# A change to a kernel

A Trainium2 kernel in raw Bass. Each change is traced through the code before it is run; then its result is given, and at the end why.

## The inputs

From the reference program:

~~~python
kernel_name = 'mk_prb_d4_jaxref_r8_e63c30'
~~~

The reference program's inputs, by name, type and shape:

~~~text
L0_attn_x: float32 [4, 1024, 128]
L0_attn_W: float32 [128, 128]
L0_attn_bias: float32 [128]
L0_ffn_W_r: float32 [128, 128]
L0_ffn_W_k: float32 [128, 128]
L0_ffn_W_v: float32 [128, 128]
L0_ffn_mu_r: float32 [128]
L0_ffn_mu_k: float32 [128]
L1_attn_qkv: float32 [128, 3, 16, 64]
L1_attn_out_w: float32 [16, 64, 128]
L1_attn_rpe_bias: float32 [16, 256]
L1_ffn_gate_w: float32 [128, 8]
L1_ffn_gate_b: float32 [8]
L1_ffn_w1: float32 [8, 128, 512]
L1_ffn_b1: float32 [8, 512]
L1_ffn_w2: float32 [8, 512, 128]
L1_ffn_b2: float32 [8, 128]
L1_ffn_ln_g: float32 [128]
L1_ffn_ln_b: float32 [128]
L2_attn_Wq: float32 [128, 128]
L2_attn_Wk: float32 [128, 128]
L2_attn_Wv: float32 [128, 128]
L2_attn_Wo: float32 [128, 128]
L2_ffn_router_w: float32 [128, 8]
L2_ffn_router_b: float32 [8]
L2_ffn_w1: float32 [8, 128, 512]
L2_ffn_b1: float32 [8, 512]
L2_ffn_w2: float32 [8, 512, 128]
L2_ffn_b2: float32 [8, 128]
L2_ffn_ow1: float32 [128, 512]
L2_ffn_ob1: float32 [512]
L2_ffn_ow2: float32 [512, 128]
L2_ffn_ob2: float32 [128]
L3_attn_conv_w: float32 [128, 1, 3]
L3_attn_maa_x: float32 [128]
L3_attn_maa_w: float32 [128]
L3_attn_maa_k: float32 [128]
L3_attn_maa_v: float32 [128]
L3_attn_maa_r: float32 [128]
L3_attn_maa_g: float32 [128]
L3_attn_maa_w1: float32 [128, 160]
L3_attn_maa_w2: float32 [5, 32, 128]
L3_attn_time_decay: float32 [128]
L3_attn_decay_w1: float32 [128, 64]
L3_attn_decay_w2: float32 [64, 128]
L3_attn_Wr: float32 [128, 128]
L3_attn_Wk: float32 [128, 128]
L3_attn_Wv: float32 [128, 128]
L3_attn_Wg: float32 [128, 128]
L3_attn_Wo: float32 [128, 128]
L3_attn_ln_w: float32 [128]
L3_attn_ln_b: float32 [128]
L3_attn_gate_w: float32 [128, 128]
L3_attn_gate_b: float32 [128]
L3_ffn_W_r: float32 [128, 128]
L3_ffn_W_k: float32 [128, 128]
L3_ffn_W_v: float32 [128, 128]
L3_ffn_mu_r: float32 [128]
L3_ffn_mu_k: float32 [128]
~~~

## The kernel

This version passes the check below. Parts that the changes do not touch are left out, as marked.

~~~python
import concourse.bass as bass
from concourse import mybir
from contextlib import ExitStack
import numpy as np
F32 = mybir.dt.float32
BF16 = mybir.dt.bfloat16
U32 = mybir.dt.uint32
I32 = mybir.dt.int32
ALU = mybir.AluOpType
ACT = mybir.ActivationFunctionType
AX = mybir.AxisListType
P = 128
B, T = 4, 1024
# ... lines 14 to 16 left out
CH = 512
# ... lines 18 to 23 left out
    def sb(self, name, shape, dt=F32):
        return self.ctx.enter_context(self.nc.sbuf_tensor(f"{self.tag}_{name}", shape, dt))
    def ps(self, name, shape=(P, CH), dt=F32):
        return self.ctx.enter_context(self.nc.psum_tensor(f"{self.tag}_{name}", list(shape), dt))
    def sem(self, name):
        s = self.nc.alloc_semaphore(f"{self.tag}_{name}")
        self.sems.append(s)
        return s
# ... lines 32 to 35 left out
def load_columns(sp, sem, dst, src, lo=0, hi=None):
    hi = hi or src.shape[1]
    cuts = list(range(lo, hi, 2048)) + [hi]
# ... lines 39 to 42 left out
    ph = Phase(nc, "init")
    loaded, made = ph.sem("loaded"), ph.sem("made")
    small_in, blank, scanned, filled, cut = (ph.sem(n) for n in ("smallin", "blank", "scanned", "filled", "cut"))
    K = P - 1
    H, S = 16, 256
# ... lines 48 to 84 left out
            dve.tensor_tensor_scan(t1[:, K:K + S], G["WA"][0:H, rpe[0]:rpe[0] + S], zero[:, 0:S], 0.0, ALU.add,
                                   ALU.add).then_inc(scanned, 1)
            dve.tensor_scalar(t2, dist, G["WA"][0:H, slopes[0]:slopes[0] + 1], None, ALU.mult).then_inc(cut, 1)
# ... lines 88 to 107 left out
    ph = Phase(nc, tag)
    X, XNT = G["X"], G["XNT"]
    stats = ph.sb("stats", [P, NT, 6])
    mean, half, sq, m2, var, sd, rstd = (ph.sb(n, [P, NT]) for n in ("mean", "half", "sq", "m2", "var", "sd", "rstd"))
# ... lines 112 to 146 left out
            def scaled(h):
                dve.wait_ge(rstd_done, h + 1)
                for c in range(h * H // CT, (h + 1) * H // CT):
                    for n in range(c * CT, (c + 1) * CT):
                        ins = scale(dve, n)
                    ins.then_inc(xn_dve, 1)
# ... lines 153 to 186 left out
    ph = Phase(nc, tag)
# ... lines 188 to 190 left out
    dx, xr, xk, sig, kr, k2, prod, delta = (ph.sb(n, [P, 2, CH]) for n in ("dx", "xr", "xk", "sig", "kr", "k2", "prod", "delta"))
# ... lines 192 to 199 left out
    dx_done, mixed, rk_done, sig_done, relu_done, k2_done, v_done, prod_done, delta_done, tr_done, x_done, wc_psum, wc_done = (
        ph.sem(n) for n in names)
# ... lines 202 to 206 left out
            def mix(c):
                s = c % 2
                dve.tensor_tensor(dx[:, s, :], tokens(c, 1), tokens(c, 0), ALU.subtract).then_inc(dx_done, 1)
                if c >= 2:
                    dve.wait_ge(rk_done, c - 1)
                dve.wait_ge(dx_done, c + 1)
                dve.scalar_tensor_tensor(xr[:, s, :], dx[:, s, :], mu_r, tokens(c, 0), ALU.mult, ALU.add)
                dve.scalar_tensor_tensor(xk[:, s, :], dx[:, s, :], mu_k, tokens(c, 0), ALU.mult, ALU.add).then_inc(mixed, 1)
# ... lines 215 to 227 left out
            def add(c):
                dve.wait_ge(tr_done, c + 1)
                rows = X[:, c * CT:(c + 1) * CT, :]
                dve.tensor_tensor(rows, rows, pst[c % NV][:, :].rearrange("p (k d) -> p k d", k=CT), ALU.add).then_inc(x_done, 1)
# ... lines 232 to 300 left out
def attention(nc, G, tag, wq_all, wk_all, wv_all, wo_all, tab, scale, w1, w2, trips, sp_extra, pool_extra, join=None):
    ph = Phase(nc, tag)
# ... lines 303 to 330 left out
    pA, pC = ([ph.ps(f"{n}{h}") for h in range(2)] for n in "AC")
    pair = ph.ps("B", (P, HG, CH))
# ... lines 333 to 336 left out
    pP = ph.ps("P")
# ... lines 338 to 341 left out
    t_ps, t_sb_a, t_sb_d, pv_ps, o_sb, y_ps, x_sb = (
        ph.sem(n) for n in ("tps", "tsba", "tsbd", "pvps", "osb", "yps", "xsb"))
# ... lines 344 to 717 left out
            def add(bank, p, j, hook):
                if p < 0:
                    return
                if join:
                    join["settled"](dve, hook)
                dve.wait_ge(y_ps, p * 2 + j + 1)
                b = p % B
                xv = groups(X[:, b * TT:(b + 1) * TT, :].rearrange("p (g k) d -> p g (k d)", g=4), j)
                dve.tensor_tensor(xv, xv, bank[:, :].rearrange("p (g t) -> p g t", g=2), ALU.add).then_inc(x_sb, 1)
# ... lines 727 to 765 left out
    ph = Phase(nc, "a2")
# ... lines 767 to 772 left out
    NS = 3
    mix = G["XR"][:, :, :].rearrange("p a b -> p (a b)").rearrange("p (i t c) -> p i t c", i=IT, t=TT)
# ... lines 775 to 809 left out
    e_ps, e_sb, weighed, o_sb, r_inv = (ph.sem(n) for n in ("eps", "esb", "weighed", "osb", "rinvs"))
# ... lines 811 to 814 left out
        half, first_n, without = (0, 0, OUT1) if n < MAXIMA else (1, MAXIMA, OUT0)
# ... lines 816 to 831 left out
    ring = {}
    def take(*use):
        ring[use] = len(ring)
    def take_pair(it, pair):
        for half in range(2):
# ... lines 837 to 1090 left out
    ph = Phase(nc, "a2o")
    X = G["X"]
    mix = G["XR"][:, :, :].rearrange("p a b -> p (a b)").rearrange("p (i t c) -> p i t c", i=4 * B, t=TT)
    rows = ph.sb("rows", [P, 2, CT, 4, 32])
    mT = ph.sb("mT", [P, 2, CH])
    pT = [ph.ps(f"T{i}") for i in range(2)]
    pY = [ph.ps(f"Y{i}") for i in range(2)]
    r_sb, t_ps, t_sb, y_ps, y_sb = (ph.sem(n) for n in ("rsb", "tps", "tsb", "yps", "ysb"))
# ... lines 1099 to 1146 left out
    ph = Phase(nc, "f1r")
    XNT, XR = G["XNT"], G["XR"]
    E, W, TL = 8, R["width"], R["tiles"]
# ... lines 1150 to 1152 left out
    io, lgt, mx, both, cum, tot, run, pos = (ph.sb(n, wide) for n in ("io", "lgt", "mx", "both", "cum", "tot", "run", "pos"))
# ... lines 1154 to 1160 left out
    count, first = ph.sb("count", [P, E]), ph.sb("first", [P, E])
# ... lines 1162 to 1165 left out
    pL, pC, pD, pE = (ph.ps(n) for n in ("L", "C", "D", "E"))
    const, own, bias_sb, bias_ps, lg_ps, both_sb, cnt_ps, dif_sb, ex_sb = (
        ph.sem(n) for n in ("const", "own", "biassb", "biasps", "lgps", "bothsb", "cntps", "difsb", "exsb"))
    ends_sb, ends_ps, past_sb, eid_ps, rows_out = (
        ph.sem(n) for n in ("endssb", "endsps", "pastsb", "eidps", "rowsout"))
# ... lines 1171 to 1274 left out
def moe_tiles(nc, G, w12, b2, R):
    ph = Phase(nc, "f1t")
    FC, NW = 4, 3
    W, TL = R["width"], R["tiles"]
# ... lines 1279 to 1288 left out
    pY = [ph.ps(f"Y{i}", (P, P)) for i in range(2)]
# ... lines 1290 to 1292 left out
    w_ok, b_ok, x_ps, x_sb, up, gelu, down, sum_sb, y_sb, spread_ps, spread_sb = (
        ph.sem(n) for n in ("wok", "bok", "xps", "xsb", "up", "gelu", "down", "sumsb", "ysb", "spreadps", "spreadsb"))
# ... lines 1295 to 1396 left out
def routing(nc, G, layer):
    W, TL = P + 1, 2 * NT + 8
    def sb(name, shape, dt):
        return layer.enter_context(nc.sbuf_tensor("f1" + name, shape, dt))
# ... lines 1401 to 1403 left out
    R["rows"] = nc.dram_tensor("f1_rows", [N, P], F32).ap()
# ... lines 1405 to 1407 left out
    R["ring_in"] = [nc.alloc_semaphore(f"f1_ringin{n}") for n in range(3)]
    R["sent"] = [nc.alloc_semaphore(f"f1_sent{n}") for n in range(3)]
    return R
def dispatch(R):
    ring, ring_in, sent = R["ring"], R["ring_in"], R["sent"]
# ... lines 1413 to 1425 left out
def collect(G, R, wts, join):
    def fetch(sp):
        G["in2_n"] = load_columns(sp, G["in2"], G["WB"], wts[1])
        join["load"](sp)
    def gather(pool, k):
        c, t = divmod(k, NT)
        place = bass.IndirectOffsetOnAxis(ap=R["slot"][:, c, t:t + 1], axis=0)
        if c == 0:
            pool.indirect_dma_start(out=R["acc"][:, t, :], out_offset=None, in_=R["outs"][:, :], in_offset=place)\
                .then_inc(R["gathered"], 16)
        else:
            if t == 0:
                pool.wait_ge(R["gathered"], 16 * NT)
            pool.indirect_dma_start(out=R["acc"][:, t, :], out_offset=None, in_=R["outs"][:, :], in_offset=place,
                                    compute_op=ALU.add).then_inc(R["joined"], 16)
    return fetch, gather
def moe_join(nc, G, rows, R, free):
# ... lines 1443 to 1450 left out
    mean, half, sq, m2, var, sd, rstd, shift = (carve(NT) for _ in range(8))
# ... lines 1452 to 1464 left out
    def vector(dve, step, x_sb, outputs):
# ... lines 1466 to 1491 left out
        if 0 <= pair < PAIRS and part == 2:
            xv = X[:, 2 * pair:2 * pair + 2, :]
# ... lines 1494 to 1517 left out
def front(nc, G, rw, rb, w1, b1, w2, b2, ow1, ob1, ow2, rows, buf, ybuf, wq, wk, wv, V9, qstack, kstack, scale, R):
    ph = Phase(nc, "f2")
    X, XNT, XR = G["X"], G["XNT"], G["XR"]
    E, FC, CAP = 8, 4, 160
    SL = E * CAP
    ST = SL // P
# ... lines 1524 to 1542 left out
        ph.sb(n, [P, NT]) for n in ("eid", "rank", "valid", "inval", "spare", "slot", "scf", "gaf", "tmp"))
# ... lines 1544 to 1547 left out
    pY = [ph.ps(f"Y{i}") for i in range(2)]
# ... lines 1549 to 1552 left out
        ph.sem(n) for n in ("biassb", "biasps", "lgps", "own", "onehot", "cntps", "slots"))
    o_up, o_relu, o_down, o_sum, o_add = (ph.sem(n) for n in ("oup", "orelu", "odown", "osum", "oadd"))
    v_ps, v_sb, j_ps, j_high, j_rest, j_mid, j_low = (
        ph.sem(n) for n in ("vps", "vsb", "jps", "jhigh", "jrest", "jmid", "jlow"))
    parts_out = [ph.sem(f"partsout{n}") for n in range(NP)]
    bt_ps, bt_sb, up, act_up, dve_up, down, act_down, yt_ps, yt_sb = (
        ph.sem(n) for n in ("btps", "btsb", "up", "actup", "dveup", "down", "actdown", "ytps", "ytsb"))
    SR = qstack.shape[1]
# ... lines 1561 to 1563 left out
    groups = [list(range(k, min(k + CT, ST))) for k in range(0, ST, CT)]
# ... lines 1565 to 1568 left out
    with nc.Block() as block:
        @block.sync
        def _(sp):
# ... lines 1572 to 1576 left out
            for j in range(1, JOBS, 2):
                b, s, _, place = job(j)
                stack = (qstack, kstack)[s]
                for a in range(3):
                    sp.wait_ge((j_high, j_mid, j_low)[a], j + 1)
                    for n, pair in enumerate(PAIRS):
                        if pair[s] == a:
                            dst = bass.AP(stack.tensor, (b * 16 * SR + n * 8) * T, [[SR * T, 16], [T, 8], [1, T]])
# ... lines 1585 to 1610 left out
        def _(pe):
# ... lines 1612 to 1702 left out
            def turn(n):
                group = groups[n]
# ... lines 1705 to 1725 left out
        def _(act):
# ... lines 1727 to 1738 left out
            def high(j):
                b, s, half, place = job(j)
# ... lines 1741 to 1743 left out
                act.activation(parts[:, place, 0, half * CH:(half + 1) * CH], pS[j % 2][:, :], ACT.Copy,
                               scale=(scale, 1.0)[s]).then_inc(j_high, 1)
# ... lines 1746 to 1770 left out
        def _(dve):
# ... lines 1772 to 1789 left out
            def split(j):
                b, s, half, place = job(j)
                cols = slice(half * CH, (half + 1) * CH)
# ... lines 1793 to 1871 left out
def wkv(nc, G, tag, w, mixer, spare, out):
    ph = Phase(nc, tag)
    X, XNT = G["X"], G["XNT"]
    HK = 8
    GN_EPS = 1e-5 * 64
    NS = B * HK
    spare = list(spare)
    def tile(name, pair=False):
# ... lines 1880 to 1892 stand in the diff
    pC = [ph.ps(f"C{i}") for i in range(2)]
    mw_r, mw_k, mw_v, mu_r, mu_k = mixer
    EARLY = 4
    SLOT = (0, 1, 2, 0, 0, 1, 2, 0)
    LAST_IN = (None, None, None, 0, 3, 1, 2, 4)
# ... lines 1898 to 1904 stand in the diff
        ph.sem(n) for n in ("ldx", "lmixed", "lrk", "lrelu", "lk2", "lsig", "lv", "ldelta", "ltr", "lx"))
    stored = ph.sem("stored")
# ... lines 1907 to 1934 stand in the diff
        return XNT[:, b, by + h * CH:by + (h + 1) * CH]
    with nc.Block() as block:
        @block.sync
        def _(sp):
            def store(c, n):
                sp.dma_start(rows_out[:, c * CT:(c + n) * CT, :], X[:, c * CT:(c + n) * CT, :]).then_inc(stored, 16)
            sp.wait_ge(l_x, EARLY)
            for b in range(2):
                sp.wait_ge(emptied["out"], 2 * b + 2)
# ... lines 1944 to 1949 left out
            sp.wait_ge(emptied["out"], 7)
            sp.wait_ge(l_x, 7)
            store(6, 1)
            sp.wait_ge(emptied["out"], 8)
            sp.wait_ge(l_x, 8)
            store(7, 1)
# ... lines 1956 to 2008 stand in the diff
                elif kind == "var":
                    pe.wait_ge(emptied["cen"], count)
                    ins = pe.matmul(out[:, :], w["mean8"], sq[:, cut], start=True, stop=True)
                else:
                    pe.wait_ge(gn_sb, b + 1)
                    for t in range(CT):
# ... lines 2015 to 2020 stand in the diff
                    pe.wait_ge(xv_sb, 2 * b + 2)
                if n >= 2:
                    pe.wait_ge(scanned, n - 1)
                else:
                    pe.wait_ge(l_x, EARLY)
                for cut in cuts:
                    ins = pe.matmul(pV[n % 2][:, cut], w["Wv8"][:, v * P:(v + 1) * P], xv[b % 2][:, cut], start=True, stop=True)
# ... lines 2028 to 2046 stand in the diff
                if LAST_IN[c] is not None:
                    pe.wait_ge(l_x, LAST_IN[c] + 1)
                if c >= EARLY:
                    pe.wait_ge(scanned, NS)
# ... lines 2051 to 2056 left out
            def turn(c):
                s = SLOT[c]
                pe.wait_ge(l_delta, c + 1)
                for t in range(CT):
# ... lines 2061 to 2090 stand in the diff
                for v in range(HK):
# ... lines 2092 to 2109 stand in the diff
            turn(4)
# ... lines 2111 to 2117 stand in the diff
        @block.scalar
# ... lines 2119 to 2137 stand in the diff
                        ins = act.copy(k[s][:, cut], src[:, :])
                    elif kind == "r":
                        ins = act.copy(r[s][:, cut], src[:, :])
                    elif kind == "g":
                        ins = act.activation(g[s][:, cut], src[:, :], ACT.Silu)
                    elif kind == "cen":
                        act.copy(yc[:, cut], src[:, :]).then_inc(yc_sb, 1)
                        ins = act.activation(sq[:, cut], src[:, :], ACT.Square)
                    else:
                        ins = act.activation(rs[:, cut], src[:, :], ACT.Ln, bias=eps[:, 0:1])
                    ins.then_inc(emptied[kind], 1)
            def decay(b):
                act.wait_ge(emptied["d2"], 2 * b + 2)
                act.activation(dec[b % 2][:, :], dec[b % 2][:, :], ACT.Exp, scale=-1.0).then_inc(dec_sb, 1)
            def deviation(b):
                act.wait_ge(emptied["var"], 2 * b + 2)
                act.activation(rs[:, :], rs[:, :], ACT.Exp, scale=-0.5).then_inc(rs_sb, 1)
            def shape(b):
                act.wait_ge(g1_sb, b + 1)
                act.activation(sq[:, :], yc[:, :], ACT.Identity, bias=w["ln_b"], scale=w["ln_w"]).then_inc(g2_sb, 1)
            def chunk(c):
                s = SLOT[c]
                act.wait_ge(l_rk, c + 1)
                if c == EARLY:
                    act.wait_ge(sum_sb, NS)
                act.activation(mkr[s], low[s], ACT.Relu).then_inc(l_relu, 1)
# ... lines 2164 to 2170 stand in the diff
            chunk(0)
# ... lines 2172 to 2205 stand in the diff
            chunk(5)
            evacuate("var", B - 1)
# ... lines 2208 to 2212 left out
        def _(dve):
            def begin(b):
# ... lines 2215 to 2241 stand in the diff
                dve.wait_ge(rs_sb, b + 1)
                dve.wait_ge(yc_sb, 2 * b + 2)
                dve.tensor_tensor(yc[:, :], yc[:, :], rs[:, :], ALU.mult).then_inc(g1_sb, 1)
            def final(b):
                dve.wait_ge(g2_sb, b + 1)
                dve.wait_ge(emptied["g"], 2 * b + 2)
                dve.tensor_tensor(yg[:, :], sq[:, :], g[b % 2][:, :], ALU.mult).then_inc(gn_sb, 1)
# ... lines 2249 to 2256 left out
            dve.tensor_scalar(less[:, :], w["conv_w"][:, 1:2], -1.0, None, ALU.add).then_inc(consts, 1)
# ... lines 2258 to 2265 left out
            def weighed(c):
                s = SLOT[c]
                dve.wait_ge(l_v, c + 1)
                dve.wait_ge(l_sig, c + 1)
                if LAST_IN[c] is not None:
                    dve.wait_ge(l_tr, LAST_IN[c] + 1)
                dve.tensor_tensor(mdelta[s], msig[s], low[s], ALU.mult).then_inc(l_delta, 1)
            def collect(c):
                rows = X[:, c * CT:(c + 1) * CT, :]
                dve.wait_ge(l_tr, c + 1)
                if c == EARLY:
                    dve.wait_ge(emptied["out"], 2 * B - 2)
                dve.tensor_tensor(rows, rows, high[SLOT[c]].rearrange("p (k d) -> p k d", k=CT), ALU.add).then_inc(l_x, 1)
            dve.wait_ge(consts, 3)
            interpolate(0)
# ... lines 2281 to 2299 stand in the diff
                for v in range(HK):
                    n, s = b * HK + v, v % 2
                    dve.wait_ge(v_ps, n + 1)
                    if v == 0:
# ... lines 2304 to 2327 stand in the diff
            interpolate(5)
            interpolate(6)
            weighed(4)
            interpolate(7)
            collect(4)
            weighed(5)
# ... lines 2334 to 2344 left out
def pack(inputs):
    a = {k: np.asarray(v) for k, v in inputs.items()}
    cols, at = [[], [], []], {}
    def put(name, m, part=0):
        m = np.asarray(m)
        if m.shape[0] < P:
            m = np.concatenate([m, np.zeros((P - m.shape[0], m.shape[1]), m.dtype)], 0)
        at[name] = (part, sum(c.shape[1] for c in cols[part]), m.shape[1])
        cols[part].append(m)
# ... lines 2354 to 2373 left out
    put("rb", a["L2_ffn_router_b"].reshape(8, 1), 1)
    put("x1", a["L2_ffn_w1"].transpose(1, 0, 2).reshape(P, 4096), 1)
    put("xb1", a["L2_ffn_b1"].reshape(32, P).T, 1)
    put("x2", a["L2_ffn_w2"].reshape(32, P, P).transpose(1, 0, 2).reshape(P, 4096), 1)
    put("xb2", a["L2_ffn_b2"].T, 1)
    put("ow1", a["L2_ffn_ow1"], 1)
# ... lines 2380 to 2398 stand in the diff
    with ExitStack() as ctx:
        def sb(name, shape, dt=F32):
            return ctx.enter_context(nc.sbuf_tensor(name, shape, dt))
        G = dict(X=sb("X", [P, NT, P]), XNT=sb("XNT", [P, B, TP]), XR=sb("XR", [P, NT, P]),
                 WA=sb("WA", [P, max(wts[0].shape[1], wts[2].shape[1])]), ident=sb("ident", [P, P]),
                 tri=sb("tri", [P, P]), ones=sb("ones", [P, P]), eps=sb("eps", [P, 1]), x_dram=x)
# ... lines 2405 to 2407 left out
        def w(name, rows=P):
            part, lo, n = at[name]
            return (G["WA"], G["WB"], G["WA"])[part][0:rows, lo:lo + n]
        tab1 = nc.dram_tensor("tab1", [16, P - 1 + T], F32).ap()
        qstack = nc.dram_tensor("qstack", [B * 16, 54, T], BF16).ap()
        kstack = nc.dram_tensor("kstack", [B * 16, 54, T], BF16).ap()
# ... lines 2414 to 2434 left out
        if "2" in stages:
            buf = nc.dram_tensor("slots", [8 * 160 + N, P], F32).ap()
            ybuf = nc.dram_tensor("slot_out", [8 * 160 + 1, P], F32).ap()
            with nc.sbuf_tensor("V9", [P, 4 * B, 4, TT, 9], F32) as V9, nc.sbuf_tensor("f2place", [P, NT], U32) as place:
# ... lines 2439 to 2445 left out
        layernorm(nc, G, "n3", lambda sp: sp.wait_ge(in3, load_columns(sp, in3, G["WA"], wts[2])))
        if "3" in stages:
# ... lines 2448 to 2454 stand in the diff
            spare += [rows[:, lo:lo + T] for lo in range(0, NT * P, T)]
            wkv(nc, G, "a3", aw, tuple(w("L3" + n) for n in ("W_r", "W_k", "W_v", "mu_r", "mu_k")), spare, out)
# ... lines 2457 to 2468 left out
~~~

## The check

Each version is built for the chip and then run in the instruction-level simulator with its race detector on. The run must end, and the outputs must be finite and agree with the reference within bounds. A version can fail by a data race, a semaphore race, a deadlock, NaN or inf, wrong values, a read of memory that it has not written, or a refusal by the build. The simulator fills memory that was never written with NaN and refuses most reads of bytes that still belong to an earlier tile. The race detector takes semaphore waits and drains, with what follows from them, as order. Queue order serves between TensorE's matmuls and transposes, except in the row-tile case below; on another engine it does not order a compute instruction's write after an earlier compute instruction's read, whatever the distance. It also counts as data races, when nothing orders them, two engines on one PSUM bank and 32-partition quadrant, reads included; two matmuls from different row tiles of one tiling mode into one bank and quadrant; and two Pool instructions in which different Q7 cores both read or both write the same 16 partitions, the cores being counted from each operand's start partition. A wait on an engine's compute instruction covers its earlier compute instructions. Most reads of SBUF or PSUM bytes last written under another tensor's name are refused, padding included.

## Change 1, to the kernel above

~~~diff
--- before.py
+++ after.py
@@ -1880,13 +1880,14 @@
         if pair:
             return [tile(f"{name}{i}") for i in range(2)]
         return spare.pop() if spare else ph.sb(name, [P, T])
-    r, k, dec, g, gate, xv = (tile(n, True) for n in ("r", "k", "dec", "g", "gate", "xv"))
-    ca, dx, x5, t5a, xw, xk, xr, xg = (tile(n) for n in ("ca", "dx", "x5", "t5a", "xw", "xk", "xr", "xg"))
+    r, k, dec, g, gate, xv, dx = (tile(n, True) for n in ("r", "k", "dec", "g", "gate", "xv", "dx"))
+    ca, cc, x5, t5a, xw, xk, xr, xg = (tile(n) for n in ("ca", "cc", "x5", "t5a", "xw", "xk", "xr", "xg"))
     yg, yc, sq, rs = (tile(n) for n in ("yg", "yc", "sq", "rs"))
-    Sf, Sr = (tile(n, True) for n in ("Sf", "Sr"))
-    Ss = tile("Ss")
+    Sf = tile("Sf", True)
+    NR = 4
+    Sr = [tile(f"Sr{i}") for i in range(NR)]
     Sb = ph.sb("Sb", [P, 2, T + 1])
-    t5b, td = ph.sb("t5b", [32, T]), ph.sb("td", [64, T])
+    t5b, td = ph.sb("t5b", [64, CH]), ph.sb("td", [P, CH])
     eps, centre, less = ph.sb("geps", [P, 1]), ph.sb("centre", [P, P]), ph.sb("less", [P, 1])
     pV = kv = [ph.ps(f"V{i}", (P, T)) for i in range(2)]
     pY = ph.ps("Y", (P, T))
@@ -1898,7 +1899,7 @@
     mdx, mxr, mxk = (ph.sb(n, [P, 3, CH]) for n in ("mdx", "mxr", "mxk"))
     mkr = [Sf[0][:, 0:CH], Sf[0][:, CH:T], Sf[1][:, 0:CH]]
     mdelta = [Sr[0][:, 0:CH], Sr[0][:, CH:T], Sr[1][:, 0:CH]]
-    msig = [Sf[1][:, CH:T], Sr[1][:, CH:T], Ss[:, 0:CH]]
+    msig = [Sf[1][:, CH:T], Sr[1][:, CH:T], Sr[2][:, 0:CH]]
     low = [t[:, 0:CH] for t in (*pV, pY)]
     high = [t[:, CH:T] for t in (*pV, pY)]
     l_dx, l_mixed, l_rk, l_relu, l_k2, l_sig, l_v, l_delta, l_tr, l_x = (
@@ -1907,28 +1908,36 @@
     rows_out = out.rearrange("(n p) d -> p n d", p=P)
     consts, ca_sb, x5_sb, dec_sb, xv_sb, rs_sb, g1_sb, g2_sb, gn_sb, yg_sb = (
         ph.sem(n) for n in ("consts", "casb", "x5sb", "decsb", "xvsb", "rssb", "g1sb", "g2sb", "gnsb", "ygsb"))
-    dx1, dx2, xv1, ln_sb, de_sb, yc_sb = (ph.sem(n) for n in ("dx1", "dx2", "xv1", "lnsb", "desb", "ycsb"))
+    dx1, dx2, xm_sb, yc_sb = (ph.sem(n) for n in ("dx1", "dx2", "xmsb", "ycsb"))
     v_ps, kv_ps, scanned, sum_sb, sr_sb, y_ps, c_ps = (
         ph.sem(n) for n in ("vps", "kvps", "scanned", "sumsb", "srsb", "yps", "cps"))
     KINDS = ("t5a", "t5b", "gate", "m_w", "m_k", "d1", "m_v", "d2", "m_r", "k", "m_g", "r", "g", "cen", "var", "out")
     emptied = {kind: ph.sem("e" + kind.replace("_", "")) for kind in KINDS}
     cuts = (slice(0, CH), slice(CH, T))
     mixed = dict(w=xw, k=xk, r=xr, g=xg)
-    FIRST = ("t5a", "t5b", "gate", "m_w", "m_k", "d1", "m_v", "d2", "m_r", "k", "m_g", "r", "g")
-    NEXT = {0: ("t5a", "t5b", "gate"), 1: ("m_w",), 2: ("d1", "m_k"), 3: ("d2", "m_v"), 4: ("k", "m_r"), 5: ("r", "m_g"), 6: ("g",)}
-    LAST = {0: ("cen",), 1: ("var",), 6: ("out",)}
+    NEXT = {0: ((("t5a", 0),), (("t5a", 1),), (("t5b", 0),)),
+            1: ((("m_w", 0), ("m_v", 0)),),
+            2: ((("m_w", 1), ("m_v", 1)),),
+            3: ((("d1", 0),), (("m_k", 0), ("m_r", 0))),
+            4: ((("d2", 0), ("d2", 1)), (("m_k", 1), ("m_r", 1))),
+            5: ((("k", 0),), (("k", 1),), (("m_g", 0), ("m_g", 1))),
+            6: ((("r", 0),), (("r", 1),), (("gate", 0),), (("gate", 1),)),
+            7: ((("g", 0),), (("g", 1),))}
+    LAST = {2: ((("cen", 0),), (("cen", 1),)), 3: ((("var", 0),), (("var", 1),)), 7: ((("out", 0),), (("out", 1),))}
     def products(b, v):
-        after = [(kind, b + 1) for kind in NEXT.get(v, ()) if b + 1 < B]
-        front = [(kind, b - 1) for kind in LAST.get(v, ()) if b]
-        return after + front if v == 6 else front + after
-    ring = [(kind, 0, h) for kind in FIRST for h in range(2)]
+        after = [tuple((kind, b + 1, h) for kind, h in group) for group in NEXT[v]] if b + 1 < B else []
+        front = [tuple((kind, b - 1, h) for kind, h in group) for group in LAST.get(v, ())] if b else []
+        return after + front if v == 7 else front + after
+    ring = [(kind, 0, h) for v in range(HK) for group in NEXT[v] for kind, h in group]
     for b in range(B):
         for v in range(HK):
-            ring += [(kind, c, h) for kind, c in products(b, v) for h in range(2)]
+            ring += [key for group in products(b, v) for key in group]
     ring += [(kind, B - 1, h) for kind in ("cen", "var", "out") for h in range(2)]
     place = {key: n for n, key in enumerate(ring)}
     def bank(kind, b, h):
         return pC[place[kind, b, h] % 2]
+    def count_of(kind, b, h):
+        return b + 1 if kind in ("t5b", "d1") else 2 * b + h + 1
     def tokens(c, by):
         return XNT[:, c // 2, by + c % 2 * CH:by + (c % 2 + 1) * CH]
     def shifted(b, h, by):
@@ -1956,53 +1965,89 @@
             sp.wait_ge(stored, 16 * 6)
         @block.gpsimd
         def _(pool):
+            def conv(b, h):
+                cut, n = cuts[h], 2 * b + h + 1
+                pool.wait_ge(ca_sb, n)
+                pool.tensor_tensor(dx[b % 2][:, cut], dx[b % 2][:, cut], ca[:, cut], ALU.add).then_inc(dx1, 1)
+                pool.wait_ge(dx1, n)
+                pool.tensor_tensor(dx[b % 2][:, cut], dx[b % 2][:, cut], cc[:, cut], ALU.add).then_inc(dx2, 1)
+            def begin(b):
+                for h in range(2):
+                    cut, n = cuts[h], 2 * b + h + 1
+                    pool.wait_ge(xm_sb, n - 2)
+                    pool.tensor_tensor(x5[:, cut], x5[:, cut], shifted(b, h, 1), ALU.add).then_inc(x5_sb, 1)
+            def add_x(b):
+                for h in range(2):
+                    cut, n = cuts[h], 2 * b + h + 1
+                    pool.wait_ge(emptied["m_v"], n)
+                    pool.tensor_tensor(xv[b % 2][:, cut], xv[b % 2][:, cut], shifted(b, h, 1), ALU.add).then_inc(xv_sb, 1)
+            def scaled(b):
+                pool.wait_ge(rs_sb, b + 1)
+                pool.wait_ge(yc_sb, 2 * b + 2)
+                pool.tensor_tensor(yc[:, :], yc[:, :], rs[:, :], ALU.mult).then_inc(g1_sb, 1)
+            def final(b):
+                pool.wait_ge(g2_sb, b + 1)
+                pool.wait_ge(emptied["g"], 2 * b + 2)
+                pool.tensor_tensor(yg[:, :], sq[:, :], g[b % 2][:, :], ALU.mult).then_inc(gn_sb, 1)
             pool.memset(eps[:, :], GN_EPS)
             pool.memset(Sb[:, :, T:T + 1], 0.0).then_inc(consts, 1)
+            pool.wait_ge(l_mixed, EARLY)
+            conv(1, 0)
+            conv(1, 1)
+            begin(1)
             for b in range(B):
                 for v in range(HK):
-                    n, s = b * HK + v, v % 2
+                    n, s, q = b * HK + v, v % 2, v % NR
                     if v == 0:
                         pool.wait_ge(emptied["r"], 2 * b + 2)
-                    if n >= 2:
-                        pool.wait_ge(y_ps, n - 1)
+                    if n >= NR:
+                        pool.wait_ge(y_ps, (n - NR) // 2 + 1)
                     pool.wait_ge(scanned, n + 1)
-                    if n:
-                        pool.wait_ge(sr_sb, n)
-                    pool.tensor_tensor(Ss[:, :], Sf[s][:, :], Sb[:, s, 1:T + 1], ALU.add).then_inc(sum_sb, 1)
+                    pool.tensor_tensor(Sr[q][:, :], Sf[s][:, :], Sb[:, s, 1:T + 1], ALU.add).then_inc(sum_sb, 1)
                     pool.wait_ge(sum_sb, n + 1)
-                    pool.tensor_tensor(Sr[s][:, :], Ss[:, :], r[b % 2][:, :], ALU.mult).then_inc(sr_sb, 1)
+                    pool.tensor_tensor(Sr[q][:, :], Sr[q][:, :], r[b % 2][:, :], ALU.mult).then_inc(sr_sb, 1)
+                    if v in (0, 1) and b + 2 < B:
+                        conv(b + 2, v)
+                    if v == 2 and b + 1 < B:
+                        add_x(b + 1)
+                    if v == 3 and b:
+                        scaled(b - 1)
+                    if v == 4 and b + 2 < B:
+                        begin(b + 2)
+                    if v == 5 and b:
+                        final(b - 1)
         @block.tensor
         def _(pe):
-            def product(kind, b, h):
+            def free(kind, b, h):
                 n = place[kind, b, h]
-                out, cut, count = pC[n % 2], cuts[h], 2 * b + h + 1
                 if n >= 2:
                     before = ring[n - 2]
-                    pe.wait_ge(emptied[before[0]], 2 * before[1] + before[2] + 1)
-                if kind in ("t5a", "t5b", "gate"):
+                    pe.wait_ge(emptied[before[0]], count_of(*before))
+            def product(kind, b, h):
+                out, cut, count = bank(kind, b, h), cuts[h], 2 * b + h + 1
+                free(kind, b, h)
+                if kind == "t5a":
                     pe.wait_ge(x5_sb, count)
-                    if kind == "t5a":
-                        ins = pe.matmul(out[:, :], w["maa_w1"][:, 0:P], x5[:, cut], start=True, stop=True)
-                    elif kind == "t5b":
-                        ins = pe.matmul(out[0:32, :], w["maa_w1"][:, P:P + 32], x5[:, cut], start=True, stop=True)
-                    else:
-                        ins = pe.matmul(out[:, :], w["gate_w"], dx[:, cut], start=True, stop=True)
-                elif kind == "m_g":
-                    pe.wait_ge(emptied["t5b"], count)
-                    ins = pe.matmul(out[:, :], w["maa_w2e"], t5b[:, cut], start=True, stop=True)
-                elif kind in ("m_w", "m_k", "m_v", "m_r"):
-                    f = "wkvr".index(kind[2])
-                    pe.wait_ge(emptied["t5a"], count)
-                    ins = pe.matmul(out[:, :], w["maa_w2"][:, f * P:(f + 1) * P], t5a[:, cut], start=True, stop=True)
-                elif kind == "d2":
-                    pe.wait_ge(emptied["d1"], count)
-                    ins = pe.matmul(out[:, :], w["decay_w2"][0:64, :], td[:, cut], start=True, stop=True)
-                elif kind in ("d1", "k", "r", "g"):
-                    name, weights, rows = {"d1": ("w", "decay_w1", 64), "k": ("k", "Wk", P), "r": ("r", "Wr", P),
-                                           "g": ("g", "Wg", P)}[kind]
-                    pe.wait_ge(emptied["m_" + name], count)
-                    pe.matmul(out[0:rows, :], w[weights], shifted(b, h, 1), start=True, stop=False)
-                    ins = pe.matmul(out[0:rows, :], w[weights], mixed[name][:, cut], start=False, stop=True)
+                    ins = pe.matmul(out[:, :], w["maa_w1"][:, 0:P], x5[:, cut], start=True, stop=True)
+                elif kind == "t5b":
+                    pe.wait_ge(x5_sb, 2 * b + 2)
+                    for half in range(2):
+                        ins = pe.matmul(out[32 * half:32 * half + 32, :], w["maa_w1"][:, P:P + 32], x5[:, cuts[half]],
+                                        start=True, stop=True)
+                elif kind == "gate":
+                    pe.wait_ge(dx2, count)
+                    ins = pe.matmul(out[:, :], w["gate_w"], dx[b % 2][:, cut], start=True, stop=True)
+                elif kind == "d1":
+                    pe.wait_ge(emptied["m_w"], 2 * b + 2)
+                    for half in range(2):
+                        pe.matmul(out[64 * half:64 * half + 64, :], w["decay_w1"], shifted(b, half, 1), start=True, stop=False)
+                    for half in range(2):
+                        ins = pe.matmul(out[64 * half:64 * half + 64, :], w["decay_w1"], xw[:, cuts[half]], start=False,
+                                        stop=True)
+                elif kind in ("k", "r", "g"):
+                    pe.wait_ge(emptied["m_" + kind], count)
+                    pe.matmul(out[:, :], w["W" + kind], shifted(b, h, 1), start=True, stop=False)
+                    ins = pe.matmul(out[:, :], w["W" + kind], mixed[kind][:, cut], start=False, stop=True)
                 elif kind == "cen":
                     pe.wait_ge(yg_sb, b + 1)
                     ins = pe.matmul(out[:, :], centre[:, :], yg[:, cut], start=True, stop=True)
@@ -2015,6 +2060,30 @@
                         lo = h * CH + t * P
                         ins = pe.matmul(out[:, t * P:(t + 1) * P], yg[:, lo:lo + P], w["Wo"], start=True, stop=True)
                 ins.then_inc(c_ps, 1)
+            def side_by_side(group):
+                for key in group:
+                    free(*key)
+                for kind, b, h in group:
+                    out, cut = bank(kind, b, h), cuts[h]
+                    if kind == "d2":
+                        pe.wait_ge(emptied["d1"], b + 1)
+                        rows = slice(64 * h, 64 * h + 64)
+                        pe.matmul(out[:, :], w["decay_w2"][rows, :], td[rows, :], start=True, stop=True).then_inc(c_ps, 1)
+                    elif kind == "m_g":
+                        pe.wait_ge(emptied["t5b"], b + 1)
+                        rows = slice(32 * h, 32 * h + 32)
+                        pe.matmul(out[:, :], w["maa_w2e"][rows, :], t5b[rows, :], start=True, stop=True).then_inc(c_ps, 1)
+                    else:
+                        pe.wait_ge(emptied["t5a"], 2 * b + h + 1)
+                        f = "wkvr".index(kind[2])
+                        rows = slice(32 * f, 32 * f + 32)
+                        pe.matmul(out[:, :], w["maa_w2"][rows, :], t5a[rows, cut], start=True, stop=True).then_inc(c_ps, 1)
+            def step(groups):
+                for group in groups:
+                    if len(group) == 1:
+                        product(*group[0])
+                    else:
+                        side_by_side(group)
             def values(n):
                 b, v = divmod(n, HK)
                 if v == 0:
@@ -2028,19 +2097,20 @@
                 ins.then_inc(v_ps, 1)
             def add(n):
                 b, v = divmod(n, HK)
-                pe.wait_ge(sr_sb, n + 1)
+                pe.wait_ge(sr_sb, n + 2)
                 if v == 0:
                     if b:
                         pe.wait_ge(yg_sb, b)
                     else:
                         pe.wait_ge(l_x, 3)
                 for cut in cuts:
-                    ins = pe.matmul(pY[:, cut], w["pick"][:, v * P:(v + 1) * P], Sr[v % 2][:, cut], start=(v == 0),
-                                    stop=(v == HK - 1), skip_group_check=True)
+                    for u in (v, v + 1):
+                        cols, sub = 32 * (u % 2 + 2 * (u // 4)), u // 2 % 2
+                        ins = pe.matmul(pY[cols:cols + 32, cut], w["pick"][:, 32 * sub:32 * sub + 32], Sr[u % NR][:, cut],
+                                        start=(sub == 0), stop=(sub == 1), skip_group_check=True)
                 ins.then_inc(y_ps, 1)
-            def both(kind, b):
-                for h in range(2):
-                    product(kind, b, h)
+            def early(v):
+                step([tuple((kind, 0, h) for kind, h in group) for group in NEXT[v]])
             def first(c):
                 s = SLOT[c]
                 pe.wait_ge(l_mixed, c + 1)
@@ -2061,30 +2131,25 @@
                     ins = pe.transpose(high[s][:, t * P:(t + 1) * P], mdelta[s][:, t * P:(t + 1) * P], G["ident"][:, :])
                 ins.then_inc(l_tr, 1)
             first(0)
-            both("t5a", 0)
+            early(0)
             first(1)
-            both("t5b", 0)
             second(0)
-            both("gate", 0)
-            both("m_w", 0)
+            early(1)
             first(2)
-            both("m_k", 0)
+            early(2)
             turn(0)
             second(1)
-            both("d1", 0)
-            both("m_v", 0)
+            early(3)
             turn(1)
             second(2)
-            both("d2", 0)
+            early(4)
             first(3)
-            both("m_r", 0)
             turn(2)
-            both("k", 0)
+            early(5)
             second(3)
-            both("m_g", 0)
+            early(6)
             turn(3)
-            both("r", 0)
-            both("g", 0)
+            early(7)
             pe.wait_ge(consts, 3)
             values(0)
             for b in range(B):
@@ -2092,18 +2157,16 @@
                     n = b * HK + v
                     if n + 1 < NS:
                         values(n + 1)
-                    if v == 0 and b:
-                        add(n - 1)
-                    for kind, c in products(b, v):
-                        for h in range(2):
-                            product(kind, c, h)
-                    if v:
-                        add(n - 1)
-            add(NS - 1)
-            both("cen", B - 1)
+                    step(products(b, v))
+                    if n and v % 2 == 0:
+                        add(n - 2)
+            add(NS - 2)
+            product("cen", B - 1, 0)
+            product("cen", B - 1, 1)
             first(4)
             first(5)
-            both("var", B - 1)
+            product("var", B - 1, 0)
+            product("var", B - 1, 1)
             second(4)
             first(6)
             second(5)
@@ -2111,7 +2174,8 @@
             first(7)
             second(6)
             turn(5)
-            both("out", B - 1)
+            product("out", B - 1, 0)
+            product("out", B - 1, 1)
             turn(6)
             second(7)
             turn(7)
@@ -2119,19 +2183,32 @@
         def _(act):
             def begin(b):
                 for h in range(2):
-                    act.activation(ca[:, cuts[h]], shifted(b, h, 0), ACT.Identity, scale=w["conv_w"][:, 0:1]).then_inc(ca_sb, 1)
+                    cut = cuts[h]
+                    if b == 0:
+                        act.activation(ca[:, cut], shifted(b, h, 0), ACT.Identity, scale=w["conv_w"][:, 0:1]).then_inc(ca_sb, 1)
+                    else:
+                        act.wait_ge(dx2, 2 * b - 1 + h)
+                        if b >= 2:
+                            act.wait_ge(emptied["m_g"], 2 * b - 3 + h)
+                        act.activation(ca[:, cut], shifted(b, h, 0), ACT.Identity, scale=w["conv_w"][:, 0:1])
+                        act.activation(cc[:, cut], shifted(b, h, 2), ACT.Identity, scale=w["conv_w"][:, 2:3])
+                        act.activation(dx[b % 2][:, cut], shifted(b, h, 1), ACT.Identity, scale=less[:, 0:1]).then_inc(ca_sb, 1)
+            def weigh_dx(b):
+                for h in range(2):
+                    act.wait_ge(dx2, 2 * b + h + 1)
+                    act.activation(x5[:, cuts[h]], dx[b % 2][:, cuts[h]], ACT.Identity, scale=w["maa_x"]).then_inc(xm_sb, 1)
             def evacuate(kind, b):
-                for h in range(2):
+                for h in range(1 if kind in ("t5b", "d1") else 2):
                     src, cut, s = bank(kind, b, h), cuts[h], b % 2
                     act.wait_ge(c_ps, place[kind, b, h] + 1)
                     if kind == "t5a":
                         ins = act.activation(t5a[:, cut], src[:, :], ACT.Tanh)
                     elif kind == "t5b":
-                        ins = act.activation(t5b[:, cut], src[0:32, :], ACT.Tanh)
+                        ins = act.activation(t5b[:, :], src[0:64, :], ACT.Tanh)
                     elif kind == "gate":
                         ins = act.activation(gate[s][:, cut], src[:, :], ACT.Sigmoid, bias=w["gate_b"])
                     elif kind == "d1":
-                        ins = act.activation(td[:, cut], src[0:64, :], ACT.Tanh)
+                        ins = act.activation(td[:, :], src[:, :], ACT.Tanh)
                     elif kind == "d2":
                         ins = act.activation(dec[s][:, cut], src[:, :], ACT.Exp, bias=w["time_decay"])
                     elif kind == "k":
@@ -2164,7 +2241,7 @@
                 act.wait_ge(l_relu, c + 1)
                 act.activation(mkr[s], mkr[s], ACT.Square).then_inc(l_k2, 1)
                 if c == EARLY + 1:
-                    act.wait_ge(y_ps, NS)
+                    act.wait_ge(y_ps, NS // 2)
                 act.activation(msig[s], high[s], ACT.Sigmoid).then_inc(l_sig, 1)
             act.wait_ge(consts, 3)
             begin(0)
@@ -2172,34 +2249,39 @@
             evacuate("t5a", 0)
             evacuate("t5b", 0)
             chunk(1)
-            evacuate("gate", 0)
             chunk(2)
             evacuate("d1", 0)
             evacuate("d2", 0)
             decay(0)
             chunk(3)
+            begin(1)
             evacuate("k", 0)
             evacuate("r", 0)
+            evacuate("gate", 0)
             evacuate("g", 0)
+            weigh_dx(1)
             for b in range(B):
+                if b + 2 < B:
+                    begin(b + 2)
                 if b + 1 < B:
-                    begin(b + 1)
+                    for kind in ("t5a", "t5b"):
+                        evacuate(kind, b + 1)
                 if b:
                     evacuate("cen", b - 1)
-                if b + 1 < B:
-                    for kind in ("t5a", "t5b", "gate"):
-                        evacuate(kind, b + 1)
-                if b:
                     evacuate("var", b - 1)
                     deviation(b - 1)
                 if b + 1 < B:
                     evacuate("d1", b + 1)
+                    evacuate("d2", b + 1)
+                    decay(b + 1)
+                if b + 2 < B:
+                    weigh_dx(b + 2)
+                if b + 1 < B:
+                    evacuate("k", b + 1)
                 if b:
                     shape(b - 1)
                 if b + 1 < B:
-                    evacuate("d2", b + 1)
-                    decay(b + 1)
-                    for kind in ("k", "r", "g"):
+                    for kind in ("r", "gate", "g"):
                         evacuate(kind, b + 1)
             evacuate("cen", B - 1)
             chunk(4)
@@ -2215,27 +2297,26 @@
                 for h in range(2):
                     cut, n = cuts[h], 2 * b + h + 1
                     dve.wait_ge(ca_sb, n)
-                    dve.scalar_tensor_tensor(dx[:, cut], shifted(b, h, 1), less[:, 0:1], ca[:, cut], ALU.mult,
+                    dve.scalar_tensor_tensor(dx[0][:, cut], shifted(b, h, 1), less[:, 0:1], ca[:, cut], ALU.mult,
                                              ALU.add).then_inc(dx1, 1)
                     dve.wait_ge(dx1, n)
-                    dve.scalar_tensor_tensor(dx[:, cut], shifted(b, h, 2), w["conv_w"][:, 2:3], dx[:, cut], ALU.mult,
+                    dve.scalar_tensor_tensor(dx[0][:, cut], shifted(b, h, 2), w["conv_w"][:, 2:3], dx[0][:, cut], ALU.mult,
                                              ALU.add).then_inc(dx2, 1)
                     dve.wait_ge(dx2, n)
-                    dve.scalar_tensor_tensor(x5[:, cut], dx[:, cut], w["maa_x"], shifted(b, h, 1), ALU.mult,
+                    dve.scalar_tensor_tensor(x5[:, cut], dx[0][:, cut], w["maa_x"], shifted(b, h, 1), ALU.mult,
                                              ALU.add).then_inc(x5_sb, 1)
-            def mix(name, b):
-                kind = "m_" + name
-                for h in range(2):
-                    cut, n = cuts[h], 2 * b + h + 1
-                    dst = xv[b % 2] if name == "v" else mixed[name]
-                    dve.wait_ge(c_ps, place[kind, b, h] + 1)
-                    dve.scalar_tensor_tensor(dst[:, cut], bank(kind, b, h)[:, :], w["maa_" + name], dx[:, cut], ALU.add,
-                                             ALU.mult).then_inc(emptied[kind], 1)
-                    if name == "v":
-                        dve.wait_ge(emptied[kind], n)
-                        dve.tensor_tensor(dst[:, cut], dst[:, cut], shifted(b, h, 1), ALU.add).then_inc(xv_sb, 1)
+            def mix(name, b, h):
+                kind, cut = "m_" + name, cuts[h]
+                dst = xv[b % 2] if name == "v" else mixed[name]
+                dve.wait_ge(c_ps, place[kind, b, h] + 1)
+                dve.scalar_tensor_tensor(dst[:, cut], bank(kind, b, h)[:, :], w["maa_" + name], dx[b % 2][:, cut], ALU.add,
+                                         ALU.mult).then_inc(emptied[kind], 1)
+            def add_x(b, h):
+                dst, cut = xv[b % 2], cuts[h]
+                dve.wait_ge(emptied["m_v"], 2 * b + h + 1)
+                dve.tensor_tensor(dst[:, cut], dst[:, cut], shifted(b, h, 1), ALU.add).then_inc(xv_sb, 1)
             def gated(b):
-                dve.wait_ge(y_ps, (b + 1) * HK)
+                dve.wait_ge(y_ps, (b + 1) * HK // 2)
                 dve.wait_ge(emptied["gate"], 2 * b + 2)
                 dve.tensor_tensor(yg[:, :], pY[:, :], gate[b % 2][:, :], ALU.mult).then_inc(yg_sb, 1)
             def scaled(b):
@@ -2281,19 +2362,26 @@
             begin(0)
             interpolate(1)
             interpolate(2)
-            mix("w", 0)
+            mix("w", 0, 0)
+            mix("v", 0, 0)
             weighed(0)
-            mix("k", 0)
-            weighed(1)
+            mix("w", 0, 1)
+            mix("v", 0, 1)
             collect(0)
             interpolate(3)
-            mix("v", 0)
+            weighed(1)
+            mix("k", 0, 0)
+            mix("r", 0, 0)
+            add_x(0, 0)
+            add_x(0, 1)
+            collect(1)
             weighed(2)
-            collect(1)
-            mix("r", 0)
+            mix("k", 0, 1)
+            mix("r", 0, 1)
             collect(2)
+            mix("g", 0, 0)
+            mix("g", 0, 1)
             weighed(3)
-            mix("g", 0)
             collect(3)
             dve.wait_ge(l_x, EARLY)
             for b in range(B):
@@ -2304,24 +2392,25 @@
                         dve.wait_ge(emptied["k"], 2 * b + 2)
                         dve.wait_ge(dec_sb, b + 1)
                     dve.tensor_tensor(kv[s][:, :], pV[s][:, :], k[b % 2][:, :], ALU.mult).then_inc(kv_ps, 1)
+                    if b and v == 1:
+                        gated(b - 1)
                     if n >= 2:
                         dve.wait_ge(sum_sb, n - 1)
                     dve.wait_ge(kv_ps, n + 1)
                     dve.tensor_tensor_scan(Sf[s][:, :], dec[b % 2][:, :], kv[s][:, :], 0.0, ALU.mult, ALU.add)
                     dve.tensor_tensor_scan(Sb[:, s, T - 1::-1], kv[s][:, ::-1], dec[b % 2][:, ::-1], 0.0,
                                            ALU.add, ALU.mult).then_inc(scanned, 1)
-                    if v == 0:
-                        if b:
-                            gated(b - 1)
-                        if b + 1 < B:
-                            begin(b + 1)
-                    if b and v == 2:
-                        scaled(b - 1)
-                    if b and v == 3:
-                        final(b - 1)
-                    if 1 <= v <= 5 and b + 1 < B:
-                        mix("wkvrg"[v - 1], b + 1)
-                    if b and v == 6:
+                    if b + 1 < B:
+                        if v in (1, 2):
+                            mix("w", b + 1, v - 1)
+                            mix("v", b + 1, v - 1)
+                        if v in (3, 4):
+                            mix("k", b + 1, v - 3)
+                            mix("r", b + 1, v - 3)
+                        if v == 5:
+                            mix("g", b + 1, 0)
+                            mix("g", b + 1, 1)
+                    if b and v == 7:
                         output(b - 1)
             gated(B - 1)
             interpolate(4)
@@ -2380,19 +2469,28 @@
     put("ob1", a["L2_ffn_ob1"].reshape(4, P).T, 1)
     put("ow2", a["L2_ffn_ow2"].reshape(4, P, P).transpose(1, 0, 2).reshape(P, 512), 1)
     put("Aconv_w", a["L3_attn_conv_w"].reshape(P, 3), 2)
-    for name in ("maa_x", "maa_w", "maa_k", "maa_v", "maa_r", "maa_g", "time_decay", "ln_w", "ln_b", "gate_b"):
+    for name in ("maa_x", "maa_w", "maa_k", "maa_v", "maa_r", "maa_g", "time_decay"):
         put("A" + name, a["L3_attn_" + name].reshape(P, 1), 2)
+    order = [0] * P
+    for h in range(16):
+        for v in range(8):
+            order[32 * (v % 2 + 2 * (v // 4)) + 16 * (v // 2 % 2) + h] = 8 * h + v
+    for name in ("ln_w", "ln_b", "gate_b"):
+        put("A" + name, a["L3_attn_" + name][order].reshape(P, 1), 2)
     put("Amaa_w1", a["L3_attn_maa_w1"], 2)
     w2 = a["L3_attn_maa_w2"]
-    put("Amaa_w2", np.concatenate([np.concatenate([w2[f] if g == f else np.zeros_like(w2[f]) for g in range(4)], 0)
-                                   for f in range(4)], 1), 2)
-    put("Amaa_w2e", w2[4], 2)
-    for name in ("decay_w1", "decay_w2", "Wr", "Wk", "Wg", "Wo", "gate_w"):
+    put("Amaa_w2", w2[0:4].reshape(P, P), 2)
+    put("Amaa_w2e", np.concatenate([w2[4], w2[4]], 0), 2)
+    for name in ("decay_w1", "Wr", "Wk"):
         put("A" + name, a["L3_attn_" + name], 2)
+    put("Adecay_w2", np.concatenate([a["L3_attn_decay_w2"]] * 2, 0), 2)
+    for name in ("Wg", "gate_w"):
+        put("A" + name, a["L3_attn_" + name][:, order], 2)
+    put("AWo", a["L3_attn_Wo"][order], 2)
     put("AWv8", np.repeat(a["L3_attn_Wv"].reshape(P, 16, 8).transpose(0, 2, 1), 8, axis=2).reshape(P, 1024), 2)
-    put("Amean8", np.kron(np.eye(16), np.full((8, 8), 1 / 8)).astype(np.float32), 2)
-    put("Apick", np.concatenate([np.kron(np.eye(16), np.ones((8, 1)) * (np.arange(8) == v)[None]) for v in range(8)],
-                                1).astype(np.float32), 2)
+    put("Amean8", np.kron(np.eye(16), np.full((8, 8), 1 / 8)).astype(np.float32)[order][:, order], 2)
+    heads = np.kron(np.eye(16), np.ones((8, 1))).astype(np.float32)
+    put("Apick", np.concatenate([heads, np.zeros_like(heads), np.zeros_like(heads), heads], 1), 2)
     rows = np.stack([a["L1_ffn_ln_g"], a["L1_ffn_ln_b"], a["L2_ffn_ob2"]])
     return [np.ascontiguousarray(np.concatenate(c, 1)) for c in cols] + [np.ascontiguousarray(rows)], at
 def build(nc, x, wts, rows, out, at, stages="0f1g23h"):
@@ -2448,7 +2546,7 @@
             names = ("conv_w maa_x maa_w maa_k maa_v maa_r maa_g time_decay ln_w ln_b gate_b maa_w1 maa_w2 decay_w1 decay_w2 "
                      "Wr Wk Wg Wo gate_w Wv8 mean8 pick").split()
             aw = {n: w("A" + n) for n in names}
-            aw["maa_w2e"] = w("Amaa_w2e", 32)
+            aw["maa_w2e"] = w("Amaa_w2e", 64)
             free = wts[2].shape[1]
             spare = [G["WA"][:, lo:lo + T] for lo in range(free, G["WA"].shape[1] - T + 1, T)]
             rows = G["XR"][:, :, :].rearrange("p n d -> p (n d)")
~~~

### Trace

1. Hunks in diff order:
- Tiles: `dx` becomes a pair, `cc` is new, `Ss` goes, `Sr` becomes four tiles. `t5b` is [64,CH], `td` is [P,CH].
- `msig[2]` moves to `Sr[2]`.
- Semaphores: `xm_sb` is added, `ln_sb` and `de_sb` go. `NEXT`/`LAST` hold groups; `count_of` gives `t5b` and `d1` one increment per b.
- Pool gains `conv`, `begin`, `add_x`, `scaled`, `final`; the Sr ring has depth 4.
- PE: `t5b`/`d1` use column tiles, `m_*`/`d2` use row tiles, and `add` takes two v per call into 32-partition strips of `pY`.
- ACT: `begin` writes `ca`, `cc`, `dx`; `weigh_dx` writes `x5`; the evacuation order changes.
- DVE: `mix` goes per half, `gated` moves to v=1, `output` to v=7; `begin`/`scaled`/`final` leave the loop.
- `pack`: `order` permutes channels, with smaller `maa_w2` and `pick`, and doubled `decay_w2` and `maa_w2e`.

2. Space. T-wide tiles go from 29 to 32 (+12 KiB), `t5b`/`td` give back 4 KiB, and part 2 shrinks by 384+960 columns. The number of spare tiles depends on left-out widths, so no total can be formed.

3. Does the permutation agree with `add`? For u=0..7, `cols` is 0,32,0,32,64,96,64,96 and `sub` is 0,0,1,1,0,0,1,1. `order` puts 8h+v at 32*(v%2+2*(v//4))+16*(v//2%2)+h. `pick` block 0 is heads|zeros, block 1 is zeros|heads. Each strip starts at sub 0 and adds at sub 1; `first_mm` clears only its own quadrant. `mean8`, `ln_w`, `ln_b`, `gate_b`, Wg, gate_w columns and Wo rows use the same order. The values agree.

4. Row tiles. `m_w`/`m_v` use rows 0 and 64, `m_k`/`m_r` 32 and 96, `d2` 0 and 64, `m_g` 0 and 32. Two members of a group are consecutive in `ring`, hence in different banks. Each `free` waits on `ring[n-2]`, which is outside the group, so no two row tiles meet in one bank. `d1` opens groups on partitions 0-63 and 64-127; the Trainium skill's PSUM page makes different quadrants independent.

5. `t5b`/`d1` counts: one evacuation each, `count_of` returns b+1, and `d2`/`m_g` wait for b+1. These match.

6. Mixed incrementers of `dx1`, `dx2`, `x5_sb`. DVE gives 1,2 for b=0; Pool starts at 3 after `pool.wait_ge(l_mixed, EARLY)`, and `interpolate(3)` follows `begin(0)` on DVE. `xv_sb`: Pool's `add_x(1)` follows a `scanned` wait that covers DVE's two. No different increments can meet a wait.

7. `ca`, `cc`, `dx` reuse. ACT b=1, h=0 waits `dx2` 1, which covers DVE's read of `ca`. For b=2, `dx2` 3 covers Pool's conv(1,0), and `m_g` 1 covers the mixes reading `dx[0]`. The gate matmul of b=0 also reads `dx[0]`; ACT evacuated gate(0) before `begin(2)`. `weigh_dx(1)` read `dx[1]`, and the chain `xm_sb`, `x5_sb`, t5a(1), c_ps precedes `begin(3)`. `x5` is rewritten only after ACT evacuated the previous t5b. Closed.

8. Sr ring. Pool n=4 waits `y_ps` 1 (pair 0,1); n=31 waits (27)//2+1=14, i.e. pair 26,27. `add(n)` waits `sr_sb` n+2, both members. `low`/`high[2]` alias pY: add(0) waits `l_x` 3, and first(4) and the late chunks follow cen(3), which waits `yg_sb` 4. ACT's late `msig` waits `y_ps` 16. Closed.

9. Could the new waits deadlock at b=1? DVE v=1 does kv, then `gated(0)` waits `y_ps` 4. PE issues add(6) at n=8 after values(9) (`scanned` 8, met) and t5a/t5b(2), which need Pool `begin(2)` from b=0 v=4 and ACT. Pool `scaled(0)` at v=3 needs cen (PE v=2) and var (PE v=3); PE's values(12) needs `scanned` 11, and DVE v=2 needs `sum_sb` 9, met. Pool `final(0)` at v=5 needs `shape(0)`, after `k(2)`, whose mixes are DVE v=3,4; their scans need at most `sum_sb` 11, already given. No cycle appears.

10. What did moving `final` remove? It was on DVE at v=3 and is now on Pool at v=5, after that step's `sr_sb` increment. At b=1 it is `final(0)`: `pool.tensor_tensor(yg[:, :], sq[:, :], g[b % 2][:, :], ALU.mult).then_inc(gn_sb, 1)` with local b=0, reading `g[0]`. ACT's `evacuate("g", 2)` in its loop b=1 writes `g[0]` through `act.activation(g[s][:, cut], src[:, :], ACT.Silu)`. What holds that write behind the read?

11. ACT's only wait there is `c_ps` for g(2,h). PE issues g(2,0) in `step(products(1, 7))`, n=15, and `return after + front if v == 7` puts `out(0)`, the product that waits `gn_sb`, after it. PE's latest waits before it:
- values(16): `scanned` 15 and `xv_sb` 6. Scan index 14 on DVE waited `sum_sb` 13, Pool index 12 (v=4). `xv_sb` 6 comes from Pool v=2.
- add(12) at n=14: `sr_sb` 14, Pool index 13 (v=5), whose increment precedes `final(0)` in issue.
- g's `emptied["m_g"]` and `free` (gate(2), emptied by ACT): DVE's m_g at n=13 had waited `sum_sb` 12.
- r(2), gate(2): `emptied["m_r"]` and `dx2` of conv(2), Pool v=0,1 at b=1... conv(2) in fact runs in loop b=0, earlier still.

12. Covering `final(0)` takes `gn_sb` 1, or `sum_sb` 15 or `sr_sb` 15 (Pool index 14). Scan n=16 waits `sum_sb` 15 and add(14) at n=16 waits `sr_sb` 16, both after g(2). DVE's n=15 scan waits only `sum_sb` 14. ACT's `shape(0)` raises `g2_sb` but never waits for Pool's `final(0)` to finish. The read of `g[0]` and the ACT write have no path between them: a data race. It recurs at b=2 on `g[1]` with final(1) and g(3).

13. Neighbouring reuse. `sq`, `yc` and `rs` are next written after cen(1)/var(1), which follow `out(0)` and its `gn_sb` wait on PE. `yg` is rewritten by gated(1) after output(0) on DVE saw c_ps of out(0). `gate[0]` was read by gated(0) at v=1, before m_g(2). `r[0]` products of b=0 precede add(6). Only `g` is open.

14. Weighed: values, counts and deadlock checks close, and space cannot be totalled. The unordered pair on `g[b % 2]` exists whatever the timing, since the race detector goes by semaphore order. The forecast is a data race, met first at Pool `final(0)` against ACT's g(2,0) evacuation.

Verdict before the run: it fails with a data race (chance of passing: 7 in 100).

### Result

The version failed with a data race.

~~~text
RaceCondition: Single-core race (core 0)
WRITE(WA) without proper synchronization with prior op READ(WA) which is Pool instruction #1165, but this WRITE is only synchronized with Pool instructions through #1164.
Prior Instruction I-34612 :  PL TensorTensor wait:S[a3_eg]>=2 out=[dt.float32@a3_yg_set:[[1024, 128], [1, 1024]]] in=[dt.float32@a3_sq_set:[[1024, 128], [1, 1024]], dt.float32@WA_set+10031:[[13229, 128], [1, 1024]]] op=AluOpType.mult  update:S[a3_gnsb]++1
Current Instruction I-35589 : ACT Activation wait:S[a3_cps]>=75 out=[dt.float32@WA_set+10031:[[13229, 128], [1, 512]]] in=[dt.float32@a3_C0_set:[[512, 128], [1, 512]], 0, 1, 0] func=ActivationFunctionType.Silu  update:S[a3_eg]++1
~~~

## Trying a fix

Steps 10 to 12 found this fault. The Pool read waiting `a3_eg` >= 2 is `final(0)` on `g[0]`, Pool #1165. The ACT write waiting `a3_cps` >= 75 is `g(2,0)`, ring place 74. ACT is synchronized only through #1164; it has to wait for `gn_sb` first.

~~~diff
--- before.py
+++ after.py
@@ -2199,4 +2199,6 @@
                     act.activation(x5[:, cuts[h]], dx[b % 2][:, cuts[h]], ACT.Identity, scale=w["maa_x"]).then_inc(xm_sb, 1)
             def evacuate(kind, b):
+                if kind == "g" and b >= 2:
+                    act.wait_ge(gn_sb, b - 1)
                 for h in range(1 if kind in ("t5b", "d1") else 2):
                     src, cut, s = bank(kind, b, h), cuts[h], b % 2
~~~

`gn_sb` reaches `b - 1` when `final(b - 2)` completes, so g(2) and g(3) are both written after the reads of their slots. The wait adds no cycle: `shape(0)` and the evacuation of g(0) precede it on ACT, and Pool step v=5 needs nothing from g(2). Every `gn_sb` increment before the last comes from Pool in order. The remaining risk is a second fault hidden behind this race in the many other moved operations. Chance of passing: 84 in 100.

The patched version passed the check.

The run confirms that the patch cures the fault; the patched version was not run on a chip. It gives up the overlap of g(2) and g(3) evacuations with the finals of two batches earlier, and both pairs are ordered by the one wait. That every `gn_sb` increment "before the last comes from Pool in order" guesses at left-out lines: the call of DVE's `final(B - 1)` is not printed.

## Why change 1 failed

The deciding rule is that a wait covers an instruction on another engine only if a chain of waits, through other engines or direct, leads back to an increment by that instruction or by a later one on its engine. An increment by an earlier instruction of that engine is not enough. It comes from the check's description and the message.

In the passing kernel `final` ran on DVE at v=3. The `m_g` mixes followed on the same engine at v=5, and PE's g product waited on `emptied["m_g"]`, so the read was covered.

The Trainium skill's "Trainium Architecture — The Big Picture" calls unsynced concurrent access to the same memory a real hazard, so a chip is exposed too.

The trace in hindsight. The forecast was right, and steps 10 to 12 decided it. One slip: step 11 writes "Pool v=0,1 at b=1" for conv(2); it runs at b=0, v=0,1, as the same line then corrects. Step 13's claim that `output(0)` "saw c_ps of out(0)" rests on left-out lines. The run of the patched version settles, for the simulator, the space total left open in step 2 and the deadlock question of step 9. Step 12's second pair, `final(1)` against g(3), is real by the code, though the message names only the first.

To carry over. When a reader of a reused tile moves to another engine, list the waits that ordered the next write of that slot through the old engine, and check that the new reader's own increment, or that of a later compute instruction or drain on its engine, reaches that write.
